# A change to a kernel

A Trainium2 kernel in Tile for eight cores. Each change is traced through the code before it is run; then its result is given, and at the end why.

## The inputs

From the reference program:

~~~python
kernel_name = 'mk_cond_resid_d1_seqx_r4_a0b8fd'
_drawn_inputs = setup_float32
def setup_float32(seed: int=0):
    np.random.seed(seed)
    _w = jnp.asarray
    def _rec_inputs():
        import jax
        import jax.numpy as jnp
        _rk = jax.random.key(0)
        x = -0.000125 + 0.9999 * jax.random.normal(jax.random.fold_in(_rk, 1), (32, 256, 256), jnp.float32)
        _lenS = 256 - jax.random.randint(jax.random.fold_in(_rk, 7), (32,), 0, max(1, 256 // 4) + 1, jnp.int32)
        _lenS2 = 256 - jax.random.randint(jax.random.fold_in(_rk, 8), (32,), 0, max(1, 256 // 4) + 1, jnp.int32)
        cond_1024 = -0.00493535 + 1.00056 * jax.random.normal(jax.random.fold_in(_rk, 11), (32, 256), jnp.float32)
        return (x, cond_1024)
    x, cond_1024 = _rec_inputs()
    def _L0_cond_setup():
        import jax, jax.numpy as jnp
        import numpy as np
        import math
        N, T, D, H = (64, 128, 256, 256)
        key = jax.random.key(0)
        k1, k2, k3, k4 = jax.random.split(key, 4)
        x = jax.random.normal(k1, (N, T, D), dtype=jnp.float32)
        h0 = jax.random.normal(k2, (N, H), dtype=jnp.float32)
        Wx = jax.random.normal(k3, (D, 4 * H), dtype=jnp.float32) / math.sqrt(D)
        Wh = jax.random.normal(k4, (H, 4 * H), dtype=jnp.float32) / math.sqrt(H)
        b = jnp.zeros((4 * H,), dtype=jnp.float32)
        return {'x': x, 'h0': h0, 'Wx': Wx, 'Wh': Wh, 'b': b}
    _L0_cond_all = _L0_cond_setup()
    _L0_cond_in = {k: v for k, v in _L0_cond_all.items() if k in ('Wx', 'Wh', 'b')}
    del _L0_cond_all
    return {'x': x, 'cond_1024': cond_1024, 'L0_cond_Wx': _L0_cond_in['Wx'], 'L0_cond_Wh': _L0_cond_in['Wh'], 'L0_cond_b': _L0_cond_in['b']}
def setup_float32(seed=0):
    import zlib
    import numpy as np
    out = dict(_drawn_inputs(seed))
    spreads = {'L0_cond_b': (0.0, 0.1)}
    factors = {'cond_1024': 4.679}
    for name, (base, spread) in spreads.items():
        noise = np.random.default_rng([zlib.crc32(name.encode()), seed]).standard_normal(out[name].shape)
        drawn = base * np.exp(spread * noise) if base else spread * noise
        out[name] = jnp.asarray(drawn.astype(out[name].dtype))
    for name, factor in factors.items():
        out[name] = (out[name] * factor).astype(out[name].dtype)
    return out
def setup_inputs():
    return {k: jnp.asarray(v).astype(jnp.bfloat16) for k, v in setup_float32(0).items()}
~~~

## The kernel

This version passes the check below.

~~~python
from concourse import mybir
import concourse.bass as bass
from concourse.masks import make_identity
from concourse.kernels.custom_comms.operand import get_peer_info
from concourse.libnrt import PhysicalAddress
from concourse.replica_groups import logical_to_physical_core_id
BF = mybir.dt.bfloat16
F32 = mybir.dt.float32
ACT = mybir.ActivationFunctionType
ALU = mybir.AluOpType
ENG = mybir.EngineType
AX = mybir.AxisListType
T = 256
S, L, W = 17, 14, 20
Q = T - S * L
K = W + L
R = 4
KA, KB = W - 1, K - 1
TOLC, TOLH = 2.0 ** -8, 2.0 ** -5
DIRECT = 2
ONE = 4
NBK = -(-W // L)
XP = (S + NBK) * R
XB = XP - R
HC = S * R
GC = HC // 2
def input_shard_spec():
    return {
        "x": (("core_a", "core_b", "hbm"), None, None),
        "cond_1024": (("core_a", "core_b", "hbm"), None),
    }
def jof(kk):
    return (kk - W) % L
def bof(kk):
    return (kk - W) // L + NBK
def sof(kk):
    return max(0, -((kk - W + Q) // L))
CH = {"i": 0, "f": 2, "o": 4, "g": 6}
def kernel(tc, ins, outs):
    nc = tc.nc
    x, cond = ins["x"], ins["cond_1024"]
    wx_d, wh_d, b_d = ins["L0_cond_Wx"], ins["L0_cond_Wh"], ins["L0_cond_b"]
    out = outs[0]
    mm = nc.tensor.matmul
    act = nc.scalar.activation
    tt = nc.vector.tensor_tensor
    with (
        tc.sbuf_pool(name="const", bufs=1) as const,
        tc.sbuf_pool(name="work", bufs=2) as work,
        tc.psum_pool(name="psum", bufs=1) as psum,
    ):
        xsb = const.tile([XP, L, 256], BF, name="xsb")
        wx = const.tile([128, 2, 1024], BF, name="wx")
        wh = const.tile([128, 2, 1024], BF, name="wh")
        bia = const.tile([128, 128], BF, name="bia")
        nc.vector.memset(bia[:], 0.0)
        h0 = const.tile([R, 256], BF, name="h0")
        xo2 = const.tile([4 * Q, 256], BF, name="xo2")
        jps = [jof(kk) for kk in range(L)]
        j0 = jps[0]
        jv = NBK * L - Q
        xblk = x[:, T - (S + NBK - 1) * L:T, :].rearrange("w (b j) d -> b w j d", j=L)
        nc.gpsimd.dma_start(out=xsb[XB:XP, jv:L], in_=x[:, 0:L - jv, :])
        def load_x(a, b):
            nc.sync.dma_start(out=xsb[0:XB, a:b], in_=xblk[:, :, a:b])
        load_x(j0, j0 + 2)
        wxv = wx_d[:, :].rearrange("(k p) g -> p k g", p=128)
        nc.sync.dma_start(out=wx[:, :, 0:512], in_=wxv[:, :, 0:512])
        nc.sync.dma_start(out=bia[0:8], in_=b_d[:].rearrange("(m p) -> m p", p=128))
        nc.sync.dma_start(out=wx[:, :, 512:1024], in_=wxv[:, :, 512:1024])
        load_x(j0 + 2, j0 + 3)
        nc.sync.dma_start(out=wh[:], in_=wh_d[:, :].rearrange("(k p) g -> p k g", p=128))
        nc.sync.dma_start(out=h0[:], in_=cond[:, :])
        load_x(j0 + 3, L)
        if j0 > 0:
            load_x(0, j0)
        nc.sync.dma_start(out=xo2[:], in_=x[:, 0:Q, :].rearrange("w t d -> t w d"))
        zz = const.tile([128, 384], BF, name="zz")
        nc.vector.memset(zz[:], 0.0)
        warm = const.tile([128, 1], F32, name="warm")
        act(warm[:], zz[:, 0:1], ACT.Sigmoid)
        idt = const.tile([128, 128], BF, name="idt")
        make_identity(nc, idt[:])
        sel = const.tile([128, 8, 64], BF, name="sel")
        nc.gpsimd.memset(sel[:], 0.0)
        nc.gpsimd.affine_select(
            out=sel[:], in_=sel[:], compare_op=ALU.not_equal, fill=1.0, base=0,
            pattern=[[-1, 8], [0, 64]], channel_multiplier=1,
        )
        hB = [const.tile([128, 2, HC], BF, name=f"hst{u}") for u in range(2)]
        cA = const.tile([128, 2, HC], F32, name="cA")
        hS = const.tile([128, 2, HC], BF, name="hS")
        cS = const.tile([128, 2, HC], F32, name="cS")
        hX = const.tile([128, 2, Q * R], BF, name="hX")
        one = const.tile([128, 1], BF, name="one")
        good = const.tile([128, 2], BF, name="good")
        goods = const.tile([128, 8, 2], BF, name="goods")
        thr = const.tile([128, 2], F32, name="thr")
        dev = const.tile([128, 2], F32, name="dev")
        flag = const.tile([1, 1], mybir.dt.int32, name="flag")
        xT = const.tile([128, L, 2, XP], BF, name="xT")
        xwA = const.tile([128, L, 8, XP], BF, name="xw")
        bT = const.tile([128, 8, 1], F32, name="bT")
        pieces = [(HC, j, 2) for j in range(0, L - ONE, 2)] + [(HC, j, 1) for j in range(L - ONE, L)] + [(Q * R, 0, 1)]
        NP = len(pieces) - 1
        osb = [const.tile([m, n, 256], BF, name=f"osb{u}") for u, (m, j, n) in enumerate(pieces)]
        every = [const.tile([m, 8, n, 256], BF, name=f"every{u}") for u, (m, j, n) in enumerate(pieces[:NP])]
        stage = [nc.dram_tensor(f"stage{u}", [8, R, m // R, n * 256], BF) if n == 1 else None for u, (m, j, n) in enumerate(pieces)]
        land = [every[u][:] if n == 2 else stage[u][:, :, :, :] for u, (m, j, n) in enumerate(pieces)]
        nc.vector.memset(cA[:], 0.0)
        nc.vector.memset(one[:], 1.0)
        bank = {n: psum.tile([128, 512], F32, name=f"b{n}") for n in ("f0", "f1", "i0", "i1", "g", "o")}
        pb = [psum.tile([128, 512], F32, name=f"bp{b}") for b in range(2)]
        tb = pb[1][:, 4 * XP:6 * XP]
        def gv(g, n):
            b, off = (bank[f"{n}{g}"], 0) if n in "fi" else (bank[n], 2 * GC * g)
            return b[:, off:off + 2 * GC].rearrange("p (m c) -> p m c", m=2)
        def first(g, kk):
            return R * sof(kk) if g == 0 else 0
        def cols(g, kk):
            return slice(g * GC + first(g, kk), (g + 1) * GC)
        def xcols(g, kk):
            c = cols(g, kk)
            return slice(c.start + R * bof(kk), c.stop + R * bof(kk))
        px = [b[:, 0:4 * XP].rearrange("p (m q) -> p m q", m=4) for b in pb]
        def c0of(j):
            return 0 if j >= jv else R
        def prep_mm(kk, b):
            a = c0of(jof(kk))
            for m in range(4 * b, 4 * b + 4):
                for k in range(2):
                    mm(px[b][:, m % 4, a:XP], wx[:, k, m * 128:(m + 1) * 128], xT[:, jof(kk), k, a:XP], start=(k == 0), stop=(k == 1))
        def prep_ev(kk, b):
            a = c0of(jof(kk))
            dst = xwA[:, jof(kk), 4 * b:4 * b + 4, a:XP]
            bb = bT[:, 4 * b:4 * b + 4].broadcast_to([128, 4, XP - a])
            if b == 0:
                t = work.tile([128, 4, XP], F32, name="pe0")
                nc.scalar.copy(t[:, :, a:XP], px[0][:, :, a:XP])
                nc.gpsimd.tensor_tensor(out=dst, in0=t[:, :, a:XP], in1=bb, op=ALU.add)
            else:
                tt(out=dst, in0=px[1][:, :, a:XP], in1=bb, op=ALU.add)
        def transp(j, pt):
            for k in range(2):
                xk = xsb[:, j, k * 128:(k + 1) * 128]
                if j >= jv:
                    mm(pt[:, k * XP:k * XP + R], xk, idt[0:XP, XB:XP], start=True, stop=True)
                mm(pt[:, k * XP + R:(k + 1) * XP], xk[0:XB], idt[0:XB, 0:XB], start=True, stop=True)
        def transp_ev(j, pt, eng):
            a = c0of(j)
            src, dst = pt.rearrange("p (k q) -> p k q", k=2)[:, :, a:XP], xT[:, j, :, a:XP]
            if eng == "v":
                nc.vector.tensor_copy(dst, src)
            else:
                nc.scalar.copy(dst, src)
        def dummy(n, dst):
            mm(dst[:, 0:n], zz[:, 0:128], zz[:, 0:n], start=True, stop=True)
        def inj(g, kk, names):
            a, xc, j = first(g, kk), xcols(g, kk), jof(kk)
            for n in names:
                c = CH[n]
                dst = gv(g, n)[:, :, a:GC]
                if kk < DIRECT:
                    mm(dst, bia[:], sel[:, c:c + 2, 0:GC - a], start=True, stop=False)
                    for m in range(2):
                        for k in range(2):
                            mm(dst[:, m], wx[:, k, (c + m) * 128:(c + m + 1) * 128], xT[:, j, k, xc], start=False, stop=(kk == 0 and m == 1 and k == 1))
                else:
                    mm(dst, idt[:], xwA[:, j, c:c + 2, xc], start=True, stop=False)
        def hb(kk):
            return hS if kk == KA else hB[kk % 2]
        def cb(kk):
            return cS if kk == KA else cA
        def hmm(g, kk, n):
            if kk == 0:
                return
            dst = gv(g, n)[:, :, first(g, kk):GC]
            for m in range(2):
                for k in range(2):
                    c0 = (CH[n] + m) * 128
                    mm(dst[:, m], wh[:, k, c0:c0 + 128], hb(kk - 1)[:, k, cols(g, kk)], start=False, stop=(k == 1 and m == 1))
        tmp = [dict(), dict()]
        def gate(g, kk, n):
            a = slice(first(g, kk), GC)
            t = tmp[g][n] = work.tile([128, 2, GC], BF if n == "o" else F32, name=f"s{n}{g}")
            act(t[:, :, a], gv(g, n)[:, :, a], ACT.Tanh if n == "g" else ACT.Sigmoid)
        def tanhc(g, kk):
            t = tmp[g]["t"] = work.tile([128, 2, GC], BF, name=f"th{g}")
            act(t[:, :, first(g, kk):GC], cb(kk)[:, :, cols(g, kk)], ACT.Tanh)
        def fc(g, kk):
            a = slice(first(g, kk), GC)
            t = tmp[g]["fc"] = work.tile([128, 2, GC], F32, name=f"fc{g}")
            tt(out=t[:, :, a], in0=tmp[g]["f"][:, :, a], in1=cb(kk - 1)[:, :, cols(g, kk)], op=ALU.mult)
        def ig(g, kk):
            a = slice(first(g, kk), GC)
            t = tmp[g]["ig"] = work.tile([128, 2, GC], F32, name=f"ig{g}")
            tt(out=t[:, :, a], in0=tmp[g]["i"][:, :, a], in1=tmp[g]["g"][:, :, a], op=ALU.mult)
        def cadd(g, kk):
            a = slice(first(g, kk), GC)
            tt(out=cb(kk)[:, :, cols(g, kk)], in0=tmp[g]["fc"][:, :, a], in1=tmp[g]["ig"][:, :, a], op=ALU.add)
        def hout(g, kk):
            a = slice(first(g, kk), GC)
            tt(out=hb(kk)[:, :, cols(g, kk)], in0=tmp[g]["o"][:, :, a], in1=tmp[g]["t"][:, :, a], op=ALU.mult)
        def out_x(kk):
            mm(pb[kk % 2][0:HC, 0:256], idt[0:XB, XB - HC:XB], xsb[0:XB, jof(kk)], start=True, stop=False)
        def out_mm(kk):
            for k in range(2):
                mm(pb[kk % 2][0:HC, k * 128:(k + 1) * 128], hB[kk % 2][:, k], idt[:], start=False, stop=(k == 1))
        def out_ev(kk):
            j = jof(kk)
            u = j // 2 if j < L - ONE else (L - ONE) // 2 + j - (L - ONE)
            dst, src = osb[u][:, j - pieces[u][1]], pb[kk % 2][0:HC]
            nc.scalar.copy(dst, src[:, 0:256])
            return u if j - pieces[u][1] == pieces[u][2] - 1 else None
        def out_first():
            mm(pb[1][0:Q * R, 0:256], idt[0:Q * R, 0:Q * R], xo2[:], start=True, stop=False)
            for k in range(2):
                mm(pb[1][0:Q * R, k * 128:(k + 1) * 128], hX[:, k], idt[:], start=False, stop=(k == 1))
        def scale():
            for n, (b, tol) in enumerate(((cS, TOLC), (hS, TOLH))):
                nc.vector.tensor_reduce(out=thr[:, n:n + 1], in_=b[:], op=ALU.max, axis=AX.XY, apply_absolute_value=True)
                nc.gpsimd.tensor_scalar(out=thr[:, n:n + 1], in0=thr[:, n:n + 1], scalar1=tol, scalar2=None, op0=ALU.mult)
        def check():
            ds = [const.tile([128, 2, HC - R], F32, name=f"d{n}") for n in range(2)]
            for d, a, b in zip(ds, (cA, hB[KB % 2]), (cS, hS)):
                tt(out=d[:], in0=a[:, :, 0:HC - R], in1=b[:, :, R:HC], op=ALU.subtract)
            for n in range(2):
                nc.vector.tensor_reduce(out=dev[:, n:n + 1], in_=ds[n][:], op=ALU.max, axis=AX.XY, apply_absolute_value=True)
            tt(out=good[:], in0=thr[:], in1=dev[:], op=ALU.is_ge)
        ov = out[:, Q:T, :].rearrange("(R w) (s j) d -> w s R j d", R=8, j=L)
        def store(u):
            m, j, n = pieces[u]
            ev = every[u][:].rearrange("(s w) R n d -> w s R (n d)", w=R)
            for w in range(R):
                nc.sync.dma_start(out=ov[w, :, :, j:j + n].rearrange("s R n d -> s R (n d)"), in_=ev[w])
        def send(col, u, rank, to):
            dst = every[u][:, rank].rearrange("p n d -> p (n d)") if pieces[u][2] == 2 else stage[u][rank].rearrange("w s e -> s w e")
            col.remote_dma(
                dst, osb[u][:].rearrange("p n d -> p (n d)"), remote_sem=col.sems[u],
                pid=to.peer_pid, routing_id=to.peer_routing_id, dma_engine_mask=to.peer_dma_mask)
        def store_stage(u):
            m, j, n = pieces[u]
            if n == 2:
                store(u)
                return
            src = stage[u][:, :, :, :].rearrange("R w s e -> (R w) s e")
            if u == NP:
                dst = out[:, 0:Q, :]
            else:
                dst = out[:, Q:T, :].rearrange("b (s j) d -> b s j d", j=L)[:, :, j:j + n].rearrange("b s j d -> b s (j d)")
            nc.sync.dma_start(out=dst, in_=src)
        with (
            tc.collective(replica_groups=[list(range(8))], shared_outs=land + [goods[:]], sems=NP + 2) as col,
            tc.manual_schedule(engines={ENG.PE, ENG.Activation, ENG.DVE, ENG.Pool}),
        ):
            for u in range(2):
                nc.vector.memset(hB[u][:], 0.0)
            for i in range(18):
                dummy(128, bank["f1"])
            for n, (b, e) in enumerate(zip(("i0", "o"), "va")):
                transp(jps[n], bank[b][:, 0:2 * XP])
                transp_ev(jps[n], bank[b][:, 0:2 * XP], e)
            for i in range(5):
                dummy(128, bank["f1"])
            def gates(g, kk):
                early = "fig" if kk < DIRECT or g == 0 else "fi"
                inj(g, kk, early)
                for n in "fig":
                    if n not in early:
                        inj(g, kk, n)
                    hmm(g, kk, n)
                    gate(g, kk, n)
                inj(g, kk, "o")
                hmm(g, kk, "o")
            for kk in range(K):
                pk = kk + 2 if DIRECT <= kk + 2 < L + DIRECT else None
                ek = kk + 1 if DIRECT <= kk + 1 < L + DIRECT else None
                ok = kk - 1 if kk - 1 >= W else None
                gates(0, kk)
                if kk > 0:
                    if ek is not None and ek > DIRECT:
                        prep_ev(ek, 1)
                    hout(1, kk - 1)
                fc(0, kk)
                ig(0, kk)
                cadd(0, kk)
                gate(0, kk, "o")
                if kk < 2:
                    transp(jps[kk + 2], tb)
                if kk == W - Q - 1:
                    hp = pb[1][:, 6 * XP:6 * XP + 2 * R].rearrange("p (k r) -> p k r", k=2)
                    for k in range(2):
                        mm(hp[:, k], h0[:, k * 128:(k + 1) * 128], idt[:R, :R], start=True, stop=True)
                if kk == 0:
                    mm(pb[1][:, 0:8], bia[:], idt[:, 0:8], start=True, stop=True)
                if kk + 2 < L:
                    transp_ev(jps[kk + 2], tb, "a")
                if kk == W - Q - 1:
                    nc.scalar.copy(hB[kk % 2][:, :, 0:R], hp)
                if kk == 0:
                    nc.scalar.copy(bT[:, :, 0], pb[1][:, 0:8])
                gates(1, kk)
                if ok is not None:
                    out_x(ok)
                    out_mm(ok)
                elif kk == W:
                    out_first()
                elif pk is None:
                    dummy(384, pb[0])
                fc(1, kk)
                ig(1, kk)
                tanhc(0, kk)
                hout(0, kk)
                gate(1, kk, "o")
                if W - Q <= kk < W:
                    nc.gpsimd.tensor_copy(hX[:, :, R * (kk - W + Q):R * (kk - W + Q + 1)], hb(kk)[:, :, 0:R])
                if pk is not None:
                    prep_mm(pk, 0)
                    prep_ev(pk, 0)
                    prep_mm(pk, 1)
                if 0 < kk < L - 3:
                    transp(jps[kk + 3], tb)
                cadd(1, kk)
                if kk == 0:
                    prep_ev(pk, 1)
                if ok is not None:
                    out_ev(ok)
                elif kk == W:
                    nc.scalar.copy(osb[NP][:, 0], pb[1][0:Q * R, 0:256])
                tanhc(1, kk)
                if kk == KA + 2:
                    scale()
            hout(1, K - 1)
            out_x(K - 1)
            out_mm(K - 1)
            out_ev(K - 1)
            check()
            order = [NP, *range(NP)]
            for arm in tc.SwitchCoreId([ENG.Pool, ENG.SP]):
                node, rank = arm.node_id_4, arm.logical % 8
                phys = [logical_to_physical_core_id(arm.logical - rank + r, node) for r in range(8)]
                chip = [PhysicalAddress.from_phys(p, node_id=node) for p in phys]
                to = [get_peer_info(pa, chip[0]) for pa in chip]
                for u in order:
                    send(col, u, rank, to[rank])
                if rank == 0:
                    for u in order:
                        col.wait_inc(col.sems[u], sum(bin(t.peer_dma_mask).count("1") for t in to), acquire=[land[u]])
                        store_stage(u)
            n = col.remote_dma_broadcast_einops(goods[:], good[:], remote_sem=col.sems[-1], repeat="R p f -> S p R f")
            col.wait_inc(col.sems[-1], n, acquire=[goods[:]])
            mm(pb[K % 2][0:1, 0:16], one[:], goods[:].rearrange("p R f -> p (R f)"), start=True, stop=True)
            with nc.allow_low_precision("a count up to 2048"):
                nc.vector.tensor_reduce(out=flag[:], in_=pb[K % 2][0:1, 0:16], op=ALU.add, axis=AX.X)
        ngood = nc.values_load(flag[0:1, 0:1], min_val=0, max_val=2048, skip_runtime_bounds_check_because="sum of 2048 zeros and ones")
        with tc.If(ngood < 2048):
            hE = hB[(K - 1) % 2]
            xj = const.tile([128, 2, 8, XP], BF, name="xj")
            xoj = const.tile([XB, 2, 256], BF, name="xoj")
            osF = const.tile([HC, L, 256], BF, name="osF")
            with tc.For_i(0, S):
                hN = work.tile([128, 2, HC], BF, name="hN")
                cN = work.tile([128, 2, HC], F32, name="cN")
                nc.vector.tensor_copy(hN[:], hE[:])
                nc.vector.tensor_copy(cN[:], cA[:])
                nc.vector.tensor_copy(hE[:, :, 0:R], hS[:, :, 0:R])
                nc.vector.tensor_copy(cA[:, :, 0:R], cS[:, :, 0:R])
                nc.vector.tensor_copy(hE[:, :, R:HC], hN[:, :, 0:HC - R])
                nc.vector.tensor_copy(cA[:, :, R:HC], cN[:, :, 0:HC - R])
                with tc.For_i(0, L // 2) as p:
                    nc.vector.tensor_copy(xj[:, :, :, R:XP], xwA[:, bass.ds(p * 2, 2), :, R:XP])
                    nc.vector.tensor_copy(xoj[:], xsb[0:XB, bass.ds(p * 2, 2)])
                    for u in range(2):
                        kk = W + u
                        po = pb[u][0:HC]
                        mm(po[:, 0:256], idt[0:XB, XB - HC:XB], xoj[:, u], start=True, stop=False)
                        fF = work.tile([128, 2, HC], F32, name="fF")
                        iF = work.tile([128, 2, HC], F32, name="iF")
                        gF = work.tile([128, 2, HC], F32, name="gF")
                        oF = work.tile([128, 2, HC], BF, name="oF")
                        tF = work.tile([128, 2, HC], BF, name="tF")
                        for n, dst in (("f", fF), ("i", iF), ("g", gF), ("o", oF)):
                            b = bank[n + "0" if n in "fi" else n][:, 0:2 * HC].rearrange("p (m c) -> p m c", m=2)
                            c = CH[n]
                            mm(b, idt[:], xj[:, u, c:c + 2, XP - HC:XP], start=True, stop=False)
                            for m in range(2):
                                for k in range(2):
                                    mm(b[:, m], wh[:, k, (c + m) * 128:(c + m + 1) * 128], hB[(kk - 1) % 2][:, k], start=False, stop=(k == 1 and m == 1))
                            act(dst[:], b, ACT.Tanh if n == "g" else ACT.Sigmoid)
                        tt(out=fF[:], in0=fF[:], in1=cA[:], op=ALU.mult)
                        tt(out=iF[:], in0=iF[:], in1=gF[:], op=ALU.mult)
                        tt(out=cA[:], in0=fF[:], in1=iF[:], op=ALU.add)
                        act(tF[:], cA[:], ACT.Tanh)
                        tt(out=hB[kk % 2][:], in0=oF[:], in1=tF[:], op=ALU.mult)
                        for k in range(2):
                            mm(po[:, k * 128:(k + 1) * 128], hB[kk % 2][:, k], idt[:], start=False, stop=(k == 1))
                        nc.scalar.copy(osF[:, bass.ds(p * 2 + u, 1)].rearrange("p o d -> p (o d)"), po[:, 0:256])
            with tc.collective(replica_groups=[list(range(8))], shared_outs=[e[:] for e in every[:NP]], sems=1) as col:
                n = sum(
                    col.remote_dma_broadcast_einops(
                        every[u][:].rearrange("p R n d -> p R (n d)"), osF[:, j:j + n].rearrange("p n d -> p (n d)"),
                        remote_sem=col.sems[0], repeat="R p f -> S p R f")
                    for u, (m, j, n) in enumerate(pieces[:NP])
                )
                col.wait_inc(col.sems[0], n, acquire=[e[:] for e in every[:NP]])
            for u in range(NP):
                store(u)
~~~

## The check

Each version is built for the chip and then run in the instruction-level simulator with its race detector on. The run must end, and the outputs must be finite and agree with the reference within bounds. A version can fail by a data race, a semaphore race, a deadlock, NaN or inf, wrong values, a read of memory that it has not written, or a refusal by the build. The simulator fills memory that was never written with NaN and refuses most reads of bytes that still belong to an earlier tile. Tile gives a tile its slot at its first write; tiles of one tag take their slots in the order in which the code first writes them, while other ready work may be reordered; a deadlock over slots is found when the kernel is built.

## Change 1, to the kernel above

~~~diff
--- before.py
+++ after.py
@@ -18,12 +18,13 @@
 KA, KB = W - 1, K - 1
 TOLC, TOLH = 2.0 ** -8, 2.0 ** -5
 DIRECT = 2
-ONE = 4
+ONE = 2
 NBK = -(-W // L)
-XP = (S + NBK) * R
+B = S + NBK
+XP = R * B
 XB = XP - R
-HC = S * R
-GC = HC // 2
+HC = R * S
+GC = 2 * S
 def input_shard_spec():
     return {
         "x": (("core_a", "core_b", "hbm"), None, None),
@@ -59,7 +60,7 @@
         jps = [jof(kk) for kk in range(L)]
         j0 = jps[0]
         jv = NBK * L - Q
-        xblk = x[:, T - (S + NBK - 1) * L:T, :].rearrange("w (b j) d -> b w j d", j=L)
+        xblk = x[:, T - (S + NBK - 1) * L:T, :].rearrange("w (b j) d -> w b j d", j=L)
         nc.gpsimd.dma_start(out=xsb[XB:XP, jv:L], in_=x[:, 0:L - jv, :])
         def load_x(a, b):
             nc.sync.dma_start(out=xsb[0:XB, a:b], in_=xblk[:, :, a:b])
@@ -74,7 +75,7 @@
         load_x(j0 + 3, L)
         if j0 > 0:
             load_x(0, j0)
-        nc.sync.dma_start(out=xo2[:], in_=x[:, 0:Q, :].rearrange("w t d -> t w d"))
+        nc.sync.dma_start(out=xo2[:], in_=x[:, 0:Q, :])
         zz = const.tile([128, 384], BF, name="zz")
         nc.vector.memset(zz[:], 0.0)
         warm = const.tile([128, 1], F32, name="warm")
@@ -87,26 +88,32 @@
             out=sel[:], in_=sel[:], compare_op=ALU.not_equal, fill=1.0, base=0,
             pattern=[[-1, 8], [0, 64]], channel_multiplier=1,
         )
-        hB = [const.tile([128, 2, HC], BF, name=f"hst{u}") for u in range(2)]
-        cA = const.tile([128, 2, HC], F32, name="cA")
-        hS = const.tile([128, 2, HC], BF, name="hS")
-        cS = const.tile([128, 2, HC], F32, name="cS")
-        hX = const.tile([128, 2, Q * R], BF, name="hX")
+        hB = [const.tile([128, 2, R, S], BF, name=f"hst{u}") for u in range(2)]
+        cA = const.tile([128, 2, R, S], F32, name="cA")
+        hS = const.tile([128, 2, R, S], BF, name="hS")
+        cS = const.tile([128, 2, R, S], F32, name="cS")
+        hX = const.tile([128, 2, R, Q], BF, name="hX")
+        selx = const.tile([XB, R, S], BF, name="selx")
         one = const.tile([128, 1], BF, name="one")
         good = const.tile([128, 2], BF, name="good")
         goods = const.tile([128, 8, 2], BF, name="goods")
         thr = const.tile([128, 2], F32, name="thr")
         dev = const.tile([128, 2], F32, name="dev")
         flag = const.tile([1, 1], mybir.dt.int32, name="flag")
-        xT = const.tile([128, L, 2, XP], BF, name="xT")
-        xwA = const.tile([128, L, 8, XP], BF, name="xw")
+        xT = const.tile([128, L, 2, R, B], BF, name="xT")
+        xwA = const.tile([128, L, 8, R, B], BF, name="xw")
         bT = const.tile([128, 8, 1], F32, name="bT")
         pieces = [(HC, j, 2) for j in range(0, L - ONE, 2)] + [(HC, j, 1) for j in range(L - ONE, L)] + [(Q * R, 0, 1)]
         NP = len(pieces) - 1
         osb = [const.tile([m, n, 256], BF, name=f"osb{u}") for u, (m, j, n) in enumerate(pieces)]
         every = [const.tile([m, 8, n, 256], BF, name=f"every{u}") for u, (m, j, n) in enumerate(pieces[:NP])]
-        stage = [nc.dram_tensor(f"stage{u}", [8, R, m // R, n * 256], BF) if n == 1 else None for u, (m, j, n) in enumerate(pieces)]
-        land = [every[u][:] if n == 2 else stage[u][:, :, :, :] for u, (m, j, n) in enumerate(pieces)]
+        land = [const.tile([128, 8, R, n * 256], BF, name=f"land{n}") for n in (1, 2)]
+        used = [0, 0]
+        stage = []
+        for m, j, n in pieces:
+            stage.append(land[n - 1][used[n - 1]:used[n - 1] + m // R])
+            used[n - 1] += m // R
+        nc.gpsimd.memset(xT[:, 0:jv, :, :, 0], 0.0)
         nc.vector.memset(cA[:], 0.0)
         nc.vector.memset(one[:], 1.0)
         bank = {n: psum.tile([128, 512], F32, name=f"b{n}") for n in ("f0", "f1", "i0", "i1", "g", "o")}
@@ -114,41 +121,35 @@
         tb = pb[1][:, 4 * XP:6 * XP]
         def gv(g, n):
             b, off = (bank[f"{n}{g}"], 0) if n in "fi" else (bank[n], 2 * GC * g)
-            return b[:, off:off + 2 * GC].rearrange("p (m c) -> p m c", m=2)
-        def first(g, kk):
-            return R * sof(kk) if g == 0 else 0
-        def cols(g, kk):
-            return slice(g * GC + first(g, kk), (g + 1) * GC)
-        def xcols(g, kk):
-            c = cols(g, kk)
-            return slice(c.start + R * bof(kk), c.stop + R * bof(kk))
+            return b[:, off:off + 2 * GC].rearrange("p (m r s) -> p m r s", m=2, r=2)
+        def sg(kk):
+            return slice(sof(kk), S)
+        def xs(kk):
+            return slice(sof(kk) + bof(kk), S + bof(kk))
         px = [b[:, 0:4 * XP].rearrange("p (m q) -> p m q", m=4) for b in pb]
-        def c0of(j):
-            return 0 if j >= jv else R
         def prep_mm(kk, b):
-            a = c0of(jof(kk))
             for m in range(4 * b, 4 * b + 4):
                 for k in range(2):
-                    mm(px[b][:, m % 4, a:XP], wx[:, k, m * 128:(m + 1) * 128], xT[:, jof(kk), k, a:XP], start=(k == 0), stop=(k == 1))
+                    mm(px[b][:, m % 4], wx[:, k, m * 128:(m + 1) * 128], xT[:, jof(kk), k].rearrange("p r b -> p (r b)"), start=(k == 0), stop=(k == 1))
         def prep_ev(kk, b):
-            a = c0of(jof(kk))
-            dst = xwA[:, jof(kk), 4 * b:4 * b + 4, a:XP]
-            bb = bT[:, 4 * b:4 * b + 4].broadcast_to([128, 4, XP - a])
+            dst = xwA[:, jof(kk), 4 * b:4 * b + 4].rearrange("p m r b -> p m (r b)")
+            bb = bT[:, 4 * b:4 * b + 4].broadcast_to([128, 4, XP])
             if b == 0:
                 t = work.tile([128, 4, XP], F32, name="pe0")
-                nc.scalar.copy(t[:, :, a:XP], px[0][:, :, a:XP])
-                nc.gpsimd.tensor_tensor(out=dst, in0=t[:, :, a:XP], in1=bb, op=ALU.add)
+                nc.scalar.copy(t[:], px[0])
+                nc.gpsimd.tensor_tensor(out=dst, in0=t[:], in1=bb, op=ALU.add)
             else:
-                tt(out=dst, in0=px[1][:, :, a:XP], in1=bb, op=ALU.add)
+                tt(out=dst, in0=px[1], in1=bb, op=ALU.add)
         def transp(j, pt):
+            pv = pt.rearrange("p (k r b) -> p k r b", k=2, r=R)
             for k in range(2):
                 xk = xsb[:, j, k * 128:(k + 1) * 128]
                 if j >= jv:
-                    mm(pt[:, k * XP:k * XP + R], xk, idt[0:XP, XB:XP], start=True, stop=True)
-                mm(pt[:, k * XP + R:(k + 1) * XP], xk[0:XB], idt[0:XB, 0:XB], start=True, stop=True)
+                    mm(pv[:, k, :, 0], xk, idt[0:XP, XB:XP], start=True, stop=True)
+                mm(pv[:, k, :, 1:B], xk[0:XB], idt[0:XB, 0:XB].rearrange("p (r b) -> p r b", r=R), start=True, stop=True)
         def transp_ev(j, pt, eng):
-            a = c0of(j)
-            src, dst = pt.rearrange("p (k q) -> p k q", k=2)[:, :, a:XP], xT[:, j, :, a:XP]
+            a = slice(0 if j >= jv else 1, B)
+            src, dst = pt.rearrange("p (q b) -> p q b", b=B)[:, :, a], xT[:, j].rearrange("p k r b -> p (k r) b")[:, :, a]
             if eng == "v":
                 nc.vector.tensor_copy(dst, src)
             else:
@@ -156,17 +157,17 @@
         def dummy(n, dst):
             mm(dst[:, 0:n], zz[:, 0:128], zz[:, 0:n], start=True, stop=True)
         def inj(g, kk, names):
-            a, xc, j = first(g, kk), xcols(g, kk), jof(kk)
+            j, rows = jof(kk), slice(2 * g, 2 * g + 2)
             for n in names:
                 c = CH[n]
-                dst = gv(g, n)[:, :, a:GC]
+                dst = gv(g, n)[:, :, :, sg(kk)]
                 if kk < DIRECT:
-                    mm(dst, bia[:], sel[:, c:c + 2, 0:GC - a], start=True, stop=False)
+                    mm(dst, bia[:], sel[:, c:c + 2, 0:2 * (S - sof(kk))], start=True, stop=False)
                     for m in range(2):
                         for k in range(2):
-                            mm(dst[:, m], wx[:, k, (c + m) * 128:(c + m + 1) * 128], xT[:, j, k, xc], start=False, stop=(kk == 0 and m == 1 and k == 1))
+                            mm(dst[:, m], wx[:, k, (c + m) * 128:(c + m + 1) * 128], xT[:, j, k, rows, xs(kk)], start=False, stop=(kk == 0 and m == 1 and k == 1))
                 else:
-                    mm(dst, idt[:], xwA[:, j, c:c + 2, xc], start=True, stop=False)
+                    mm(dst, idt[:], xwA[:, j, c:c + 2, rows, xs(kk)], start=True, stop=False)
         def hb(kk):
             return hS if kk == KA else hB[kk % 2]
         def cb(kk):
@@ -174,38 +175,35 @@
         def hmm(g, kk, n):
             if kk == 0:
                 return
-            dst = gv(g, n)[:, :, first(g, kk):GC]
+            dst = gv(g, n)[:, :, :, sg(kk)]
             for m in range(2):
                 for k in range(2):
                     c0 = (CH[n] + m) * 128
-                    mm(dst[:, m], wh[:, k, c0:c0 + 128], hb(kk - 1)[:, k, cols(g, kk)], start=False, stop=(k == 1 and m == 1))
+                    mm(dst[:, m], wh[:, k, c0:c0 + 128], hb(kk - 1)[:, k, 2 * g:2 * g + 2, sg(kk)], start=False, stop=(k == 1 and m == 1))
         tmp = [dict(), dict()]
         def gate(g, kk, n):
-            a = slice(first(g, kk), GC)
-            t = tmp[g][n] = work.tile([128, 2, GC], BF if n == "o" else F32, name=f"s{n}{g}")
-            act(t[:, :, a], gv(g, n)[:, :, a], ACT.Tanh if n == "g" else ACT.Sigmoid)
+            t = tmp[g][n] = work.tile([128, 2, 2, S], BF if n == "o" else F32, name=f"s{n}{g}")
+            act(t[:, :, :, sg(kk)], gv(g, n)[:, :, :, sg(kk)], ACT.Tanh if n == "g" else ACT.Sigmoid)
         def tanhc(g, kk):
-            t = tmp[g]["t"] = work.tile([128, 2, GC], BF, name=f"th{g}")
-            act(t[:, :, first(g, kk):GC], cb(kk)[:, :, cols(g, kk)], ACT.Tanh)
+            t = tmp[g]["t"] = work.tile([128, 2, 2, S], BF, name=f"th{g}")
+            act(t[:, :, :, sg(kk)], cb(kk)[:, :, 2 * g:2 * g + 2, sg(kk)], ACT.Tanh)
         def fc(g, kk):
-            a = slice(first(g, kk), GC)
-            t = tmp[g]["fc"] = work.tile([128, 2, GC], F32, name=f"fc{g}")
-            tt(out=t[:, :, a], in0=tmp[g]["f"][:, :, a], in1=cb(kk - 1)[:, :, cols(g, kk)], op=ALU.mult)
+            t = tmp[g]["fc"] = work.tile([128, 2, 2, S], F32, name=f"fc{g}")
+            tt(out=t[:, :, :, sg(kk)], in0=tmp[g]["f"][:, :, :, sg(kk)], in1=cb(kk - 1)[:, :, 2 * g:2 * g + 2, sg(kk)], op=ALU.mult)
         def ig(g, kk):
-            a = slice(first(g, kk), GC)
-            t = tmp[g]["ig"] = work.tile([128, 2, GC], F32, name=f"ig{g}")
-            tt(out=t[:, :, a], in0=tmp[g]["i"][:, :, a], in1=tmp[g]["g"][:, :, a], op=ALU.mult)
+            t = tmp[g]["ig"] = work.tile([128, 2, 2, S], F32, name=f"ig{g}")
+            tt(out=t[:, :, :, sg(kk)], in0=tmp[g]["i"][:, :, :, sg(kk)], in1=tmp[g]["g"][:, :, :, sg(kk)], op=ALU.mult)
         def cadd(g, kk):
-            a = slice(first(g, kk), GC)
-            tt(out=cb(kk)[:, :, cols(g, kk)], in0=tmp[g]["fc"][:, :, a], in1=tmp[g]["ig"][:, :, a], op=ALU.add)
+            tt(out=cb(kk)[:, :, 2 * g:2 * g + 2, sg(kk)], in0=tmp[g]["fc"][:, :, :, sg(kk)], in1=tmp[g]["ig"][:, :, :, sg(kk)], op=ALU.add)
         def hout(g, kk):
-            a = slice(first(g, kk), GC)
-            tt(out=hb(kk)[:, :, cols(g, kk)], in0=tmp[g]["o"][:, :, a], in1=tmp[g]["t"][:, :, a], op=ALU.mult)
+            tt(out=hb(kk)[:, :, 2 * g:2 * g + 2, sg(kk)], in0=tmp[g]["o"][:, :, :, sg(kk)], in1=tmp[g]["t"][:, :, :, sg(kk)], op=ALU.mult)
+        def flat(a):
+            return a.rearrange("p r s -> p (r s)")
         def out_x(kk):
-            mm(pb[kk % 2][0:HC, 0:256], idt[0:XB, XB - HC:XB], xsb[0:XB, jof(kk)], start=True, stop=False)
+            mm(pb[kk % 2][0:HC, 0:256], flat(selx[:]), xsb[0:XB, jof(kk)], start=True, stop=False)
         def out_mm(kk):
             for k in range(2):
-                mm(pb[kk % 2][0:HC, k * 128:(k + 1) * 128], hB[kk % 2][:, k], idt[:], start=False, stop=(k == 1))
+                mm(pb[kk % 2][0:HC, k * 128:(k + 1) * 128], flat(hB[kk % 2][:, k]), idt[:], start=False, stop=(k == 1))
         def out_ev(kk):
             j = jof(kk)
             u = j // 2 if j < L - ONE else (L - ONE) // 2 + j - (L - ONE)
@@ -215,42 +213,43 @@
         def out_first():
             mm(pb[1][0:Q * R, 0:256], idt[0:Q * R, 0:Q * R], xo2[:], start=True, stop=False)
             for k in range(2):
-                mm(pb[1][0:Q * R, k * 128:(k + 1) * 128], hX[:, k], idt[:], start=False, stop=(k == 1))
+                mm(pb[1][0:Q * R, k * 128:(k + 1) * 128], flat(hX[:, k]), idt[:], start=False, stop=(k == 1))
         def scale():
             for n, (b, tol) in enumerate(((cS, TOLC), (hS, TOLH))):
-                nc.vector.tensor_reduce(out=thr[:, n:n + 1], in_=b[:], op=ALU.max, axis=AX.XY, apply_absolute_value=True)
+                nc.vector.tensor_reduce(out=thr[:, n:n + 1], in_=b[:].rearrange("p a r s -> p (a r) s"), op=ALU.max, axis=AX.XY, apply_absolute_value=True)
                 nc.gpsimd.tensor_scalar(out=thr[:, n:n + 1], in0=thr[:, n:n + 1], scalar1=tol, scalar2=None, op0=ALU.mult)
         def check():
-            ds = [const.tile([128, 2, HC - R], F32, name=f"d{n}") for n in range(2)]
+            ds = [const.tile([128, 2 * R, S - 1], F32, name=f"d{n}") for n in range(2)]
             for d, a, b in zip(ds, (cA, hB[KB % 2]), (cS, hS)):
-                tt(out=d[:], in0=a[:, :, 0:HC - R], in1=b[:, :, R:HC], op=ALU.subtract)
+                a, b = (t[:].rearrange("p a r s -> p (a r) s") for t in (a, b))
+                tt(out=d[:], in0=a[:, :, 0:S - 1], in1=b[:, :, 1:S], op=ALU.subtract)
             for n in range(2):
                 nc.vector.tensor_reduce(out=dev[:, n:n + 1], in_=ds[n][:], op=ALU.max, axis=AX.XY, apply_absolute_value=True)
             tt(out=good[:], in0=thr[:], in1=dev[:], op=ALU.is_ge)
         ov = out[:, Q:T, :].rearrange("(R w) (s j) d -> w s R j d", R=8, j=L)
         def store(u):
             m, j, n = pieces[u]
-            ev = every[u][:].rearrange("(s w) R n d -> w s R (n d)", w=R)
+            ev = every[u][:].rearrange("(w s) R n d -> w s R (n d)", w=R)
             for w in range(R):
                 nc.sync.dma_start(out=ov[w, :, :, j:j + n].rearrange("s R n d -> s R (n d)"), in_=ev[w])
         def send(col, u, rank, to):
-            dst = every[u][:, rank].rearrange("p n d -> p (n d)") if pieces[u][2] == 2 else stage[u][rank].rearrange("w s e -> s w e")
-            col.remote_dma(
-                dst, osb[u][:].rearrange("p n d -> p (n d)"), remote_sem=col.sems[u],
-                pid=to.peer_pid, routing_id=to.peer_routing_id, dma_engine_mask=to.peer_dma_mask)
+            m, o = pieces[u][0] // R, osb[u][:].rearrange("p n d -> p (n d)")
+            bits = [1 << b for b in range(16) if to.peer_dma_mask >> b & 1]
+            col.remote_dma_fused([
+                bass.RemoteDMATransfer(
+                    dma_engine_mask=sum(bits[w::R]), srcs=[bass.Src(o[w * m:(w + 1) * m])],
+                    dsts=[bass.Dst(stage[u][:, rank, w], rid=to.peer_routing_id, pnc=to.peer_pid, write_sem=col.sems[u].sem)])
+                for w in range(R)
+            ])
         def store_stage(u):
             m, j, n = pieces[u]
-            if n == 2:
-                store(u)
-                return
-            src = stage[u][:, :, :, :].rearrange("R w s e -> (R w) s e")
             if u == NP:
-                dst = out[:, 0:Q, :]
+                dst = out[:, 0:Q, :].rearrange("b t d -> t b d")
             else:
-                dst = out[:, Q:T, :].rearrange("b (s j) d -> b s j d", j=L)[:, :, j:j + n].rearrange("b s j d -> b s (j d)")
-            nc.sync.dma_start(out=dst, in_=src)
+                dst = out[:, Q:T, :].rearrange("b (s j) d -> b s j d", j=L)[:, :, j:j + n].rearrange("b s j d -> s b (j d)")
+            nc.sync.dma_start(out=dst, in_=stage[u][:].rearrange("s R w e -> s (R w) e"))
         with (
-            tc.collective(replica_groups=[list(range(8))], shared_outs=land + [goods[:]], sems=NP + 2) as col,
+            tc.collective(replica_groups=[list(range(8))], shared_outs=[t[:] for t in land] + [goods[:]], sems=NP + 2) as col,
             tc.manual_schedule(engines={ENG.PE, ENG.Activation, ENG.DVE, ENG.Pool}),
         ):
             for u in range(2):
@@ -296,7 +295,7 @@
                 if kk + 2 < L:
                     transp_ev(jps[kk + 2], tb, "a")
                 if kk == W - Q - 1:
-                    nc.scalar.copy(hB[kk % 2][:, :, 0:R], hp)
+                    nc.scalar.copy(hB[kk % 2][:, :, :, 0], hp)
                 if kk == 0:
                     nc.scalar.copy(bT[:, :, 0], pb[1][:, 0:8])
                 gates(1, kk)
@@ -313,7 +312,7 @@
                 hout(0, kk)
                 gate(1, kk, "o")
                 if W - Q <= kk < W:
-                    nc.gpsimd.tensor_copy(hX[:, :, R * (kk - W + Q):R * (kk - W + Q + 1)], hb(kk)[:, :, 0:R])
+                    nc.gpsimd.tensor_copy(hX[:, :, :, kk - W + Q], hb(kk)[:, :, :, 0])
                 if pk is not None:
                     prep_mm(pk, 0)
                     prep_ev(pk, 0)
@@ -323,6 +322,8 @@
                 cadd(1, kk)
                 if kk == 0:
                     prep_ev(pk, 1)
+                elif kk == L:
+                    nc.gpsimd.tensor_copy(selx[:], idt[0:XB, 0:XB].rearrange("p (r b) -> p r b", r=R)[:, :, NBK - 1:B - 1])
                 if ok is not None:
                     out_ev(ok)
                 elif kk == W:
@@ -345,7 +346,7 @@
                     send(col, u, rank, to[rank])
                 if rank == 0:
                     for u in order:
-                        col.wait_inc(col.sems[u], sum(bin(t.peer_dma_mask).count("1") for t in to), acquire=[land[u]])
+                        col.wait_inc(col.sems[u], sum(bin(t.peer_dma_mask).count("1") for t in to), acquire=[stage[u]])
                         store_stage(u)
             n = col.remote_dma_broadcast_einops(goods[:], good[:], remote_sem=col.sems[-1], repeat="R p f -> S p R f")
             col.wait_inc(col.sems[-1], n, acquire=[goods[:]])
@@ -355,34 +356,36 @@
         ngood = nc.values_load(flag[0:1, 0:1], min_val=0, max_val=2048, skip_runtime_bounds_check_because="sum of 2048 zeros and ones")
         with tc.If(ngood < 2048):
             hE = hB[(K - 1) % 2]
-            xj = const.tile([128, 2, 8, XP], BF, name="xj")
+            xj = const.tile([128, 2, 8, R, S], BF, name="xj")
             xoj = const.tile([XB, 2, 256], BF, name="xoj")
             osF = const.tile([HC, L, 256], BF, name="osF")
             with tc.For_i(0, S):
-                hN = work.tile([128, 2, HC], BF, name="hN")
-                cN = work.tile([128, 2, HC], F32, name="cN")
+                hN = work.tile([128, 2, R, S], BF, name="hN")
+                cN = work.tile([128, 2, R, S], F32, name="cN")
                 nc.vector.tensor_copy(hN[:], hE[:])
                 nc.vector.tensor_copy(cN[:], cA[:])
-                nc.vector.tensor_copy(hE[:, :, 0:R], hS[:, :, 0:R])
-                nc.vector.tensor_copy(cA[:, :, 0:R], cS[:, :, 0:R])
-                nc.vector.tensor_copy(hE[:, :, R:HC], hN[:, :, 0:HC - R])
-                nc.vector.tensor_copy(cA[:, :, R:HC], cN[:, :, 0:HC - R])
+                nc.vector.tensor_copy(hE[:, :, :, 0], hS[:, :, :, 0])
+                nc.vector.tensor_copy(cA[:, :, :, 0], cS[:, :, :, 0])
+                for a in range(2):
+                    nc.vector.tensor_copy(hE[:, a, :, 1:S], hN[:, a, :, 0:S - 1])
+                    nc.vector.tensor_copy(cA[:, a, :, 1:S], cN[:, a, :, 0:S - 1])
                 with tc.For_i(0, L // 2) as p:
-                    nc.vector.tensor_copy(xj[:, :, :, R:XP], xwA[:, bass.ds(p * 2, 2), :, R:XP])
+                    for u in range(2):
+                        nc.vector.tensor_copy(xj[:, u], xwA[:, bass.ds(p * 2 + u, 1), :, :, NBK:B].rearrange("p o m r s -> p (o m) r s"))
                     nc.vector.tensor_copy(xoj[:], xsb[0:XB, bass.ds(p * 2, 2)])
                     for u in range(2):
                         kk = W + u
                         po = pb[u][0:HC]
-                        mm(po[:, 0:256], idt[0:XB, XB - HC:XB], xoj[:, u], start=True, stop=False)
-                        fF = work.tile([128, 2, HC], F32, name="fF")
-                        iF = work.tile([128, 2, HC], F32, name="iF")
-                        gF = work.tile([128, 2, HC], F32, name="gF")
-                        oF = work.tile([128, 2, HC], BF, name="oF")
-                        tF = work.tile([128, 2, HC], BF, name="tF")
+                        mm(po[:, 0:256], flat(selx[:]), xoj[:, u], start=True, stop=False)
+                        fF = work.tile([128, 2, R, S], F32, name="fF")
+                        iF = work.tile([128, 2, R, S], F32, name="iF")
+                        gF = work.tile([128, 2, R, S], F32, name="gF")
+                        oF = work.tile([128, 2, R, S], BF, name="oF")
+                        tF = work.tile([128, 2, R, S], BF, name="tF")
                         for n, dst in (("f", fF), ("i", iF), ("g", gF), ("o", oF)):
-                            b = bank[n + "0" if n in "fi" else n][:, 0:2 * HC].rearrange("p (m c) -> p m c", m=2)
+                            b = bank[n + "0" if n in "fi" else n][:, 0:2 * HC].rearrange("p (m r s) -> p m r s", m=2, r=R)
                             c = CH[n]
-                            mm(b, idt[:], xj[:, u, c:c + 2, XP - HC:XP], start=True, stop=False)
+                            mm(b, idt[:], xj[:, u, c:c + 2], start=True, stop=False)
                             for m in range(2):
                                 for k in range(2):
                                     mm(b[:, m], wh[:, k, (c + m) * 128:(c + m + 1) * 128], hB[(kk - 1) % 2][:, k], start=False, stop=(k == 1 and m == 1))
@@ -393,7 +396,7 @@
                         act(tF[:], cA[:], ACT.Tanh)
                         tt(out=hB[kk % 2][:], in0=oF[:], in1=tF[:], op=ALU.mult)
                         for k in range(2):
-                            mm(po[:, k * 128:(k + 1) * 128], hB[kk % 2][:, k], idt[:], start=False, stop=(k == 1))
+                            mm(po[:, k * 128:(k + 1) * 128], flat(hB[kk % 2][:, k]), idt[:], start=False, stop=(k == 1))
                         nc.scalar.copy(osF[:, bass.ds(p * 2 + u, 1)].rearrange("p o d -> p (o d)"), po[:, 0:256])
             with tc.collective(replica_groups=[list(range(8))], shared_outs=[e[:] for e in every[:NP]], sems=1) as col:
                 n = sum(
~~~

### Trace

1. The diff in order.
- Constants: `ONE` 4→2, `B = 19`, `GC = 2 * S = 34`. `XP = 76`, `XB = 72` and `HC = 68` keep their values.
- `xblk` and `xo2`: row order becomes batch-major.
- `hB`, `cA`, `hS`, `cS`, `hX`, `xT` and `xwA` gain split axes (R, S), (R, Q) or (R, B). `selx` is new, and so is a memset of `xT[:, 0:jv, :, :, 0]`.
- `land` becomes two SBUF tiles, and `stage` becomes slices of them.
- `sg` and `xs` replace `first`, `cols` and `xcols`. Group g becomes batch rows 2g and 2g+1.
- `prep_*`, `transp*`, `inj`, `hmm`, the gates, `out_*`, `scale` and `check` are re-indexed.
- `send` uses `remote_dma_fused`, and `store_stage` reads SBUF.
- Main loop: the `hp` copy, the `hX` copy and the `selx` copy. The acquire becomes `stage[u]`.
- The fallback is re-indexed.

2. Input rows. `x[:, 4:256]` is 252 = 18*14, so xsb row w*18+b' at j holds t = 4+14b'+j. Rows 72..75 hold t = 0..3 at j = 10..13 (`jv = 28-18 = 10`). `transp` sends those four to b = 0 and the others to b = b'+1. For j < 10, b = 0 of `xT` is written only by the new memset, which comes before `prep_mm` reads it. The row layout is consistent.

3. Step indices. kk=0 and kk=1 give `sof` = 1 and `bof` = 0, so `xs` is 1..17 and `sg` is 1..16. kk=2 gives j=10 and `xs` 0..16, with b = 0 valid at j = 10..13. kk=6 has `bof` 1, and kk=20 through 33 have 2, so `xs` is 2..18. All stay inside B = 19. The h0 copy at kk = W-Q-1 = 1 fills `hB[1][:, :, :, 0]`, and kk=2 reads it there.

4. Operand shapes. At kk<2 the bias matmul has out [128,2,2,16] and moving [128,2,32], 64 columns on both sides. Whether the builder minds the differing rank is not printed. `tensor_tensor` now has three free dimensions, for example [2,2,16]. The Trainium skill's Vector operand page gives it three 3-D patterns, and the SBUF page keeps partitions in a separate channel count, so three free dimensions fit.

5. PSUM. Could the g and o banks have two groups open at once? `gates(0, kk)` ends its matmuls into offset 0..67 before `gates(1, kk)` starts at 68..135. The Trainium skill's PSUM page says a first matmul clears bits, not data, so the finished group stays. This closes.

6. Sizes. Pieces: six with n=2 use 6*17 = 102 rows of `land2`, and two with n=1 plus 18 rows use 52 of `land1`; both fit in 128. The new tiles take 16 + 32 = 48 KiB. `every` takes 6*8+2*4 = 56 KiB, as before. xsb, xT, xwA, the weights, osb and the fallback add about 55 KiB, far under 208.

7. Output rows. `selx` takes idt columns r*18+1+s, so output row r*17+s gets x at t = 4+14(s+1)+j = 18+14s+j = Q+14s+j, as wanted. The Pool copy is issued at kk=14, and the first `out_x` comes at kk=21. `send` slices rows w*17..w*17+16 into `stage[u][:, rank, w]`, and `store_stage` merges (R w) to the batch. For NP the rows are w*18+t, matching `xo2` and flattened `hX`.

8. Semaphores. NP = 8, so sems 0..8 serve the pieces and 9 serves goods. The four fused masks `bits[w::R]` partition the peer mask, so their popcounts add up to the waited count. A mask of fewer than four bits would leave an empty transfer; the masks are not printed.

9. Who writes each recurrent value before its reader? `hmm(g, kk, n)` reads only rows 2g and 2g+1. For g=1 the previous `hout(1, kk - 1)` stands after `gates(0, kk)` and before `gates(1, kk)`. `out_mm(ok)` comes later still. These close.

10. The `hX` copy is another reader: `nc.gpsimd.tensor_copy(hX[:, :, :, kk - W + Q], hb(kk)[:, :, :, 0])`. It takes s = 0 for all four rows. In the loop it stands after `hout(0, kk)` and `gate(1, kk, "o")`. Has `hout(1, kk)` run by then? No: `cadd(1, kk)` and `tanhc(1, kk)` come later in the trip, and `hout(1, kk)` is reached only in trip kk+1. In the old layout group 0 was columns 0..33 in (s, row) order, so columns 0..3 all belonged to group 0. Now rows 2 and 3 belong to group 1.

11. Following it by hand. At kk=2, `hB[0]` rows 2,3 at s=0 still hold the memset zero, since kk=0 wrote only s≥1. At kk=3, `hB[1]` rows 2,3 hold h0. At kk=10 they hold the state of kk=8. These are stale but finite. Tile follows traced order, so no dependency makes this copy wait for a later write.

12. Last trip, kk = 19 = KA: `hb(19)` is `hS`. Its only writers are `hout(0, 19)` (rows 0,1) and `hout(1, 19)` (rows 2,3), the latter in trip 20. No memset touches `hS`; the hst tiles and `cA` have one. So the copy reads rows 2,3 of `hS` at s=0 before any write. No earlier tile held these bytes; they carry the fill, NaN. Column 17 of `hX` rows 2,3 becomes NaN. `out_first` at kk=20 uses it as stationary against the identity, giving NaN in `pb[1]` rows 2*18+17 and 3*18+17, then `osb[NP]`, then out at t = 17.

13. Remaining places. `check` and `scale` run after both halves are written. The fallback takes `xwA` b = 2..18 and shifts s by one, consistent with the layout. Nothing there fails earlier.

14. Forecast. The fault at the `hX` copy is certain on every schedule. Stale values from kk=2 on would show only in the final comparison. The never-written half of `hS` at kk=19 puts NaN on the way to the output while the run is still going. The cause is a read ahead of its write, close to G, but the NaN fill is how it should surface.

Verdict before the run: it produces NaN or inf (chance of passing: 4 in 100).

### Result

The version read memory that it had not written, or went out of bounds.

~~~text
concourse.bass_interp.WorkerFailure: Worker process crashed during simulation: 1 (exit code 1), 2 (exit code 1), 3 (exit code 1), 4 (exit code 1), 5 (exit code 1), 6 (exit code 1), 7 (exit code 1), 8 (exit code 1)
Worker 1 raised RuntimeError: Attempt to read data for sbuf tensor hS_138 (id: 19) accessed memory that's partially uninitialized
(The other workers' errors are in this exception's `raised`, and on stderr.)
~~~

## Trying a fix

Step 12 found this fault: the message's `hS_138`, "partially uninitialized", is the `hS` whose rows 2 and 3 the `hX` copy reads at kk = 19, before `hout(1, 19)`. The copy has to follow both `hout` calls; directly after `hout(1, kk - 1)` also mends step 11's stale columns.

~~~diff
--- before.py
+++ after.py
@@ -281,4 +281,6 @@
                         prep_ev(ek, 1)
                     hout(1, kk - 1)
+                    if W - Q <= kk - 1 < W:
+                        nc.gpsimd.tensor_copy(hX[:, :, :, kk - 1 - W + Q], hb(kk - 1)[:, :, :, 0])
                 fc(0, kk)
                 ig(0, kk)
@@ -312,6 +314,4 @@
                 hout(0, kk)
                 gate(1, kk, "o")
-                if W - Q <= kk < W:
-                    nc.gpsimd.tensor_copy(hX[:, :, :, kk - W + Q], hb(kk)[:, :, :, 0])
                 if pk is not None:
                     prep_mm(pk, 0)
~~~

Trips 3 to 20 now copy steps 2 to 19 into columns 0 to 17 after all four rows exist. The last copy precedes `out_first` in trip 20, and `hb(kk - 1)` is not rewritten before trip kk + 1. No space is added. The remaining risk is a fault the crash hid in the fused sends, such as a mask too small for four transfers, or in the new landing tiles; it seems modest. Chance of passing: 77 in 100.

The patched version passed the check.

The pass confirms the forecast: no second fault showed behind the first, and the sends with their masks held in the check (the patched version was not run on a chip). The two edits cure the fault; the copy waits only for rows it reads, and every part of the change stays. A copy per half, each behind its own `hout(g, kk)`, would also have served by the code. Removing the early copy and adding the later one were tested together.

## Why change 1 failed

The deciding rule comes from the check: a read of unwritten SBUF bytes by a copy such as this one is refused. In the kernel before change 1 the copy took `hb(kk)[:, :, 0:R]`, columns 0 to 3 of group 0's 34, just written by `hout(0, kk)`.

By the code a chip would be harmed too (not run): batch rows 2 and 3 of each core would get the memset zeros at t = 0, earlier states at t = 1 to 16 and unwritten bytes at t = 17.

The trace in hindsight. Steps 10 to 12 reached the real cause, but the way the run ends was misjudged. Step 10 decided it, by placing `hout(1, kk)` in the following trip; step 12 found the unwritten half.

Step 12 is false from "Column 17 of `hX` rows 2,3 becomes NaN" through "out at t = 17": the simulator refused the read itself, so no NaN reached `hX`. Step 14 is false for the same reason at "puts NaN on the way to the output while the run is still going" and at "the NaN fill is how it should surface": the run stopped at that read. Step 3 is false at "`xs` is 1..17" for kk=0 and kk=1: `slice(1, 17)` takes 1 to 16, as `sg` does; the forecast does not rest on it.

Step 8 left the peer masks open and step 4 the operand rank; the pass of the patched version settles both for the check.

To carry over. When a change regroups a buffer's columns between two staggered halves, check each side reader of that buffer: every row it takes must already be written at that point of the trip, including in a trip that switches to a tile with no memset.
